# A change to a kernel

A Trainium2 kernel in raw Bass. Each change is traced through the code before it is run; then its result is given, and at the end why.

## The inputs

From the reference program:

~~~python
kernel_name = 'mk_vit_tower_cls_d2_tok_img1024_r4_85040b'
~~~

The reference program's inputs, by name, type and shape:

~~~text
x: float32 [32, 3, 96, 96]
cls_tok: float32 [1, 1, 256]
L0_tok_cls_token: float32 [1, 1, 256]
L0_tok_cls_pos_embedding: float32 [1, 1, 256]
L0_tok_ln1_g: float32 [768]
L0_tok_ln1_b: float32 [768]
L0_tok_W: float32 [768, 256]
L0_tok_bias: float32 [256]
L0_tok_ln2_g: float32 [256]
L0_tok_ln2_b: float32 [256]
L0_attn_w_attn: float32 [768, 256]
L0_attn_w_proj: float32 [256, 256]
L0_ffn_weight: float32 [256, 256]
L0_ffn_aux_weight1: float32 [256, 256]
L0_ffn_aux_weight2: float32 [256, 256]
L0_ffn_bias: float32 [256]
L1_attn_Wq: float32 [256, 256]
L1_attn_bq: float32 [256]
L1_attn_Wk: float32 [256, 256]
L1_attn_bk: float32 [256]
L1_attn_Wv: float32 [256, 256]
L1_attn_bv: float32 [256]
L1_attn_Wo: float32 [256, 256]
L1_attn_bo: float32 [256]
L1_attn_head_mask: float32 [16]
L1_ffn_Wg: float32 [256, 16]
L1_ffn_bg: float32 [16]
L1_ffn_W1: float32 [16, 256, 1024]
L1_ffn_b1: float32 [16, 1024]
L1_ffn_W2: float32 [16, 1024, 256]
L1_ffn_b2: float32 [16, 256]
~~~

## The kernel

This version passes the check below. Parts that the changes do not touch are left out, as marked.

~~~python
import functools
from contextlib import ExitStack
import numpy as np
import concourse.bass as bass
from concourse import mybir
F32 = mybir.dt.float32
BF16 = mybir.dt.bfloat16
U32 = mybir.dt.uint32
ALU = mybir.AluOpType
ACT = mybir.ActivationFunctionType
AX = mybir.AxisListType
NIMG, CH, IMG, PATCH, DIM = 32, 3, 96, 16, 256
HP = IMG // PATCH
SEQ = HP * HP + 2
NTOK = NIMG * SEQ
HEADS, HD = 16, 16
KC = DIM // 128
PC = CH * PATCH * PATCH // 128
TILE_IMGS = 3
TROWS = TILE_IMGS * SEQ
TILES = -(-NIMG // TILE_IMGS)
GROUP_IMGS = 6
GCOLS = GROUP_IMGS * SEQ
GROUPS = -(-NIMG // GROUP_IMGS)
PAIRS = NIMG // 2
PCOLS = 2 * SEQ
BROW = 64
PROWS = BROW + SEQ
HSTART = [0, 3, 6, 9, 12, 13]
VW = HD + 1
EXP, HID = 16, 1024
ROW = 2 * DIM + 2
HC = HID // 128
CAP = -(-NTOK // EXP)
ECOLS = 96
GROWS = 80
XBUF = 1280
XNB = 3
VIMGS = 12
XROWS = 128
XGROUPS = [(0, 1), (1, 2), (2, 4), (4, 7), (7, 11)]
XG = 3
SLOTS = 4
EPS = 1e-5
MAGIC = 12582912.0
NEG = -1.0e30
DROP = 65536.0
TAB = {"ident": 128, "head": 8, "quarter": 4, "block": HEADS, "upto": TROWS, "iota": EXP, "ids": TILES, "pos": DIM}
COLS = {"g1": PC, "be1": PC, "bq": KC, "bk": KC, "bv": KC, "gate": KC * EXP, "b1": EXP * HC}
LIVE_ROWS = ["L0_tok_bias", "L0_ffn_bias", "L1_attn_bo", "L1_ffn_bg", "L1_attn_head_mask"]
def constants():
# ... lines 52 to 58 left out
        at = 2 if h == HEADS - 1 else h % 3
# ... lines 60 to 72 left out
    pos = np.tile(one, (TILE_IMGS, 1)).astype(np.float32)
    parts = {"ident": np.eye(128, dtype=np.float32), "head": head, "quarter": quarter, "block": block, "upto": upto, "iota": iota, "ids": ids, "pos": pos}
    tab = np.zeros((128, sum(TAB.values())), np.float32)
    at = 0
    for name, width in TAB.items():
# ... lines 78 to 83 left out
def score_order(w):
    f, r, i, d = np.meshgrid(np.arange(KC), np.arange(2), np.arange(4), np.arange(HD), indexing="ij")
    return w[..., ((8 * r + 4 * f + i) * HD + d).reshape(-1)]
def by_rows(w):
    return np.ascontiguousarray(w.reshape(-1, 128, w.shape[-1]).transpose(1, 0, 2).reshape(128, -1))
def laid_out(inputs):
# ... lines 90 to 98 left out
    gain, add, cls_pos = [np.zeros((XROWS, DIM), np.float32) for _ in range(3)]
    for a in range(TILE_IMGS):
        at = a * SEQ
# ... lines 102 to 108 left out
    return {
# ... lines 110 to 118 left out
        "in_w1": inputs["L1_ffn_W1"], "in_w2": inputs["L1_ffn_W2"], "in_b2": inputs["L1_ffn_b2"]}
def rows(t):
    return min(TROWS, NTOK - t * TROWS)
def cols(t):
    return slice(t * TROWS, t * TROWS + rows(t))
def gcols(g):
    return slice(g * GCOLS, min((g + 1) * GCOLS, NTOK))
def bc(ap, axis, n):
    v = ap.unsqueeze(axis)
    shape = list(v.shape)
    shape[axis] = n
    return v.to_broadcast(shape)
PAIR, TILE, LAYER, EAGER = 7.41, 13.26, 122.3, 311.95
GOAL = {"xs": -93.1, "cs": -310.0, "bs": -102.8, "asum": 15.0, "qs": -223.3, "fB": -96.3, "fW": 10.1, "wo": 45.6, "bo": -63.5,
# ... lines 133 to 135 left out
COST = {"pe": {"cs": 3.5, "bs": 2.6, "qs": 0.3, "fB": 1.75, "fW": 1.75, "bo": 0.9, "tok": 2.62, "lnt": 0.36, "qk": 3.12, "v": 0.88, "s0": 0.85, "s1": 0.62,
# ... lines 137 to 142 left out
HANDOVER = {"pe": 0.22, "dve": 0.1, "act": 0.12, "pool": 0.12, "sp": 3.0}
ARRIVES = {("pe", "cs"): 6.0, ("pe", "bs"): 6.0, ("dve", "asum"): 10.0, ("dve", "wo"): 25.0, ("pe", "fB"): 22.0}
XARRIVES = [8.5, 11.0, 15.0, 20.0, 26.0]
EMPTIES = {"cs": "dve", "bs": "dve", "qs": "dve", "fB": "act", "fW": "act", "bo": "dve", "tok": "dve", "lnt": "act", "ot": "act", "proj": "dve",
           "ffn": "dve", "log": "dve", "cnt": "dve", "v": "act", "qk": "act"}
STATS = ("xs", "tok", "lns")
def last_pair(t):
    return min((TILE_IMGS * t + TILE_IMGS - 1) // 2, PAIRS - 1)
def needs():
    after = {}
    def step(engine, kind, l, n, *before):
        after[(engine, kind, l, n)] = list(before)
    def pair(engine, kind, m):
        return [(engine, kind) + divmod(m, PAIRS)] if m >= 0 else []
# ... lines 157 to 200 left out
    for m in range(4 * SLOTS):
# ... lines 202 to 242 left out
    after = needs()
    engines = list(COST)
    orders = {e: [] for e in engines}
# ... lines 246 to 248 left out
    norms, stats, uses, xns = [], [], [], []
# ... lines 250 to 259 left out
        before = list(after[s])
# ... lines 261 to 267 left out
        at = max(free[e], ARRIVES.get((e, kind), 0.0))
# ... lines 269 to 279 left out
        at, s, name = min(chosen, key=lambda c: c[0])
# ... lines 281 to 297 left out
def order(engine):
    return plan()[engine]
def tower(nc, i, k, out):
    tasks = order("pe")
    uses = {}
# ... lines 303 to 323 left out
    xbuf = nc.dram_tensor("expert_in", [XBUF, ROW], F32, kind="Internal").ap()
    with ExitStack() as ctx:
        def sb(name, shape, dt=F32):
            return ctx.enter_context(nc.sbuf_tensor(name, shape, dt))
        def sem(name):
            return ctx.enter_context(nc.semaphore(name))
        def carve(arena, sizes):
            at, found = 0, []
            for s in sizes:
                found.append(arena[:, at:at + s])
                at += s
            return found
        early = sb("early", [128, 19584])
# ... lines 337 to 342 left out
        w1s = [s[:, 0:2048].rearrange("p (k n) -> p k n", k=KC) for s in slot]
        w2s = [s[:, 2048:4096].rearrange("p (c n) -> p c n", c=HC) for s in slot]
        mid = sb("mid", [128, 14312])
# ... lines 346 to 348 left out
        P = P_.rearrange("p (b h n) -> p b h n", b=2, h=HEADS)
# ... lines 350 to 356 left out
        xe_, xeT_, hT_, ysb_, b2B_ = carve(mid, [EXP * ROW, EXP * KC * ECOLS, 2 * HC * CAP, 2 * DIM, 2 * DIM])
        xe = xe_.rearrange("p (e n) -> p e n", e=EXP)
        xeT = xeT_.rearrange("p (e k n) -> p e k n", e=EXP, k=KC)
        hT = hT_.rearrange("p (b c n) -> p b c n", b=2, c=HC)
        ysb = ysb_.rearrange("p (b n) -> p b n", b=2)
        b2B = b2B_.rearrange("p (b n) -> p b n", b=2)
        tokens = sb("tokens", [TROWS, TILES, ROW])
# ... lines 364 to 371 left out
        attn0 = sb("attn0", [128, 4 * KC * DIM])
        attn1 = sb("attn1", [128, 4 * KC * DIM])
        qkvT, wqkvT = [w[:, 0:3 * KC * DIM].rearrange("p (k n) -> p k n", k=KC) for w in (attn0, attn1)]
        projT, woT = [w[:, 3 * KC * DIM:4 * KC * DIM].rearrange("p (k n) -> p k n", k=KC) for w in (attn0, attn1)]
        ffnW = sb("ffnW", [128, KC, DIM])
        cols_ = sb("cols", [128, sum(COLS.values())])
        g1, be1, bq, bk, bv, gateW_, b1T = carve(cols_, COLS.values())
        gateW = gateW_.rearrange("p (k n) -> p k n", k=KC)
        tab = sb("tab", [128, sum(TAB.values())])
        ident, headm, quarterm, blockm, upto, iota, ids, addA = carve(tab, TAB.values())
# ... lines 382 to 406 left out
        idf = sb("idf", [TROWS, TILES])
# ... lines 408 to 410 left out
        pos = sb("pos", [TROWS, 2])
        drop = sb("drop", [TROWS, 1])
        base = sb("base", [TROWS, 2])
        sloti = sb("sloti", [TROWS, TILES], U32)
        idx = sb("idx", [CAP, 2], U32)
        bank = [ctx.enter_context(nc.psum_tensor(f"bank{b}", [128, 1024], F32)) for b in range(4)]
# ... lines 417 to 419 left out
        G = [bank[3][:, 0:512], bank[3][:, 512:1024], bank[2][:, 0:512]]
        Hp = [bank[0][:, :].rearrange("p (f n) -> p f n", f=2), bank[1][:, :].rearrange("p (f n) -> p f n", f=2)]
        Yp = [G[2], Op]
# ... lines 423 to 430 left out
        km_ready, vb_ready = sem("km_ready"), sem("vb_ready")
        v_spread = [sem("v_spread0"), sem("v_spread1")]
        s_full, p_ready, p_exp, pt_full, pt_ready = sem("s_full"), sem("p_ready"), sem("p_exp"), sem("pt_full"), sem("pt_ready")
        o_full, on_ready = sem("o_full"), sem("on_ready")
        bo_added, tanh_ready, neg_ready, oh_ready, se_ready = (
            sem("bo_added"), sem("tanh_ready"), sem("neg_ready"), sem("oh_ready"), sem("se_ready"))
        slots_ready, scattered, pad_zero, ohs_ready = sem("slots_ready"), sem("scattered"), sem("pad_zero"), sem("ohs_ready")
        xe_loaded = [sem(f"xe_loaded{j}") for j in range(-(-EXP // XG))]
        xe_full, xe_free = [sem("xe_full0"), sem("xe_full1")], [sem("xe_free0"), sem("xe_free1")]
        w1_here, w2_here = [sem(f"w1_here{s}") for s in range(SLOTS)], [sem(f"w2_here{s}") for s in range(SLOTS)]
        w1_used = [sem(f"w1_used{s}") for s in range(SLOTS)]
        hid_full, hid_act, hid_dve = [[sem(f"{n}{b}") for b in range(2)] for n in ("hid_full", "hid_act", "hid_dve")]
        y_full, y_taken, r_ready, r_stored, b2_here = [[sem(f"{n}{b}") for b in range(2)] for n in ("y_full", "y_taken", "r_ready", "r_stored", "b2_here")]
        stored = sem("stored")
        dve_done, pool_done = sem("dve_done"), sem("pool_done")
        def chain(eng, s):
            count = [0]
            def link(ins):
                count[0] += 1
                ins.then_inc(s, 1)
                eng.wait_ge(s, count[0])
            return link
        def v_spread_count(u):
            return sum(16 * 3 * (rows(v % TILES) // SEQ) for v in range(u % 2, u + 1, 2))
        def v3(image, count):
            at = image % VIMGS
            half = v3a if at < 6 else v3b
            return half[:, at % 6:at % 6 + count, :]
        def g_use(n):
            return n % 3, n // 3
        def emptied(eng, n):
            b, g = g_use(n)
            eng.wait_ge(g_free[b], g + 1)
        def half_w1(queue, s, e, half):
            queue.dma_start(w1s[s][:, half, :], i["in_w1"][e, half * 128:(half + 1) * 128, :].rearrange("e p n -> p (e n)")).then_inc(w1_here[s], 16)
        def half_w2(queue, s, e, half):
            at = slice(half * HC // 2, (half + 1) * HC // 2)
            queue.dma_start(w2s[s][:, at, :], i["in_w2"][e, half * HID // 2:(half + 1) * HID // 2, :].rearrange("e (c p) n -> p (e c) n", p=128)).then_inc(w2_here[s], 16)
        first_loads = [(load, s, half) for s in range(SLOTS) for load in (half_w1, half_w2) for half in range(2)]
        out_rows = out.rearrange("b s n -> (b s) n")
        block = ctx.enter_context(nc.Block())
        @block.sync
        def _(sp):
            def by_feature(j):
                t0, t1 = XGROUPS[j]
                sp.dma_start(xT_[:, t0 * PC * TROWS:t1 * PC * TROWS], i["in_xf"][:, t0 * PC * TROWS:t1 * PC * TROWS]).then_inc(l_xf[j], 16)
            sp.dma_start(tokW.rearrange("p k n -> p (k n)"), i["in_tokw"]).then_inc(l_tokw, 16)
            by_feature(0)
            sp.dma_start(attn0[:, :], i["in_attn0"]).then_inc(l_attn0, 16)
            by_feature(1)
            by_feature(2)
            sp.dma_start(maskb[:, :], k["k_mask"]).then_inc(l_mask, 16)
            by_feature(3)
            by_feature(4)
            sp.dma_start(temp_[:, 0:3 * KC * DIM], i["in_ffn0"]).then_inc(l_ffn0, 16)
            sp.dma_start(attn1[:, :], i["in_attn1"]).then_inc(l_attn1, 16)
            sp.dma_start(xbuf.rearrange("(p r) n -> p (r n)", p=128), k["k_empty"]).then_inc(l_zero, 16)
            for kind, l, n in order("sp"):
                m = l * TILES + n + 1
                first = 2 * PAIRS * l + TILE_IMGS * n
                count = rows(n) // SEQ
                emptied(sp, uses[(kind, l, n)])
                if m == 3:
                    emptied(sp, uses[("fW", 0, 0)])
                if first + count > VIMGS:
                    sp.wait_ge(vb_ready, (first + count - 1 - VIMGS) // 2 + 1)
                for a in range(count):
                    for j in range(3):
                        sp.dma_start(v3(first + a, 1)[j * SEQ:(j + 1) * SEQ, 0, :], vt[a * SEQ:(a + 1) * SEQ, (m - 1) % 2, :]).then_inc(v_spread[(m - 1) % 2], 16)
            for t in range(TILES):
                emptied(sp, uses[("proj", 1, t)])
                sp.dma_start(out_rows[cols(t), :], h[0:rows(t), t, :]).then_inc(stored, 16)
            sp.wait_ge(scattered, 16 * TILES)
            for e in range(0, EXP, 2):
                sp.dma_start(xe[0:GROWS, e, :], xbuf[e * CAP:e * CAP + GROWS, :]).then_inc(xe_loaded[e // XG], 16)
            with sp.Fori(1, EXP // SLOTS) as it:
                for s in range(SLOTS):
                    sp.wait_ge(w1_used[s], it)
                    for half in range(2):
                        half_w1(sp, s, bass.ds(it * SLOTS + s, 1), half)
                    sp.wait_ge(y_full[s % 2], it * (SLOTS // 2) + s // 2 - 1)
                    for half in range(2):
                        half_w2(sp, s, bass.ds(it * SLOTS + s, 1), half)
        @block.gpsimd
        def _(pool):
# ... lines 516 to 529 left out
            for kind, l, n in order("pool"):
# ... lines 531 to 568 left out
                elif kind == "scat":
# ... lines 570 to 572 left out
                    eng.indirect_dma_start(out=xbuf[0:NTOK, :], out_offset=bass.IndirectOffsetOnAxis(ap=sloti[0:r, n:n + 1], axis=0),
                                           in_=tokens[0:r, n, :], in_offset=None, bounds_check=NTOK - 1, oob_is_err=False).then_inc(scattered, 16)
            pool.wait_ge(o_full, 2 * PAIRS)
            eng.memset(xeT[:, :, :, CAP:ECOLS], 0.0).then_inc(pad_zero, 1)
            for b in range(2):
                pool.dma_start(b2B[0:CAP, b, :], i["in_b2"][b, :].partition_broadcast(CAP)).then_inc(b2_here[b], 16)
            pool.wait_ge(stored, 16 * TILES)
            def results(b):
                eng.indirect_dma_start(out=out_rows, out_offset=bass.IndirectOffsetOnAxis(ap=idx[:, b:b + 1], axis=0), in_=ysb[0:CAP, b, :],
                                       in_offset=None, bounds_check=NTOK - 1, oob_is_err=False).then_inc(r_stored[b], 16)
            with pool.Fori(0, EXP // 2 - 1) as it:
                for b in range(2):
                    pool.wait_ge(r_ready[b], it + 1)
                    pool.dma_start(b2B[0:CAP, b, :], i["in_b2"][bass.ds(it * 2 + b + 2, 1), :].rearrange("e n -> (e n)").partition_broadcast(CAP)
                                   ).then_inc(b2_here[b], 16)
                    results(b)
            for b in range(2):
                pool.wait_ge(r_ready[b], EXP // 2)
                results(b)
            for b in range(2):
                pool.wait_ge(r_stored[b], 16 * EXP // 2)
        @block.tensor
        def _(pe):
            mm, tr = nc.tensor.matmul, nc.tensor.transpose
            def take(n):
                b, m = g_use(n)
                if m:
                    pe.wait_ge(g_free[b], m)
                return G[b], g_full[b]
# ... lines 602 to 749 left out
            def transpose(j):
                pe.wait_ge(xe_loaded[j], 16 * min(XG, EXP - XG * j))
                if j >= 2:
                    pe.wait_ge(xe_free[j % 2], j // 2)
                for e in range(XG * j, min(XG * j + XG, EXP)):
                    for kc in range(KC):
                        at = ((e - XG * j) * KC + kc) * CAP
                        ins = tr(G[j % 2][:, at:at + CAP], xe[0:CAP, e, DIM + kc * 128:DIM + kc * 128 + 128], ident[0:CAP, 0:CAP])
                ins.then_inc(xe_full[j % 2], 1)
            def transposed(j):
                pe.wait_ge(xe_free[j % 2], j // 2 + 1)
# ... lines 761 to 763 left out
            transpose(1)
            pe.wait_ge(pad_zero, 1)
            def experts(it, first=False):
                for s in range(SLOTS):
                    b = s % 2
                    if first and s % XG == 0:
                        transposed(s // XG)
                    pe.wait_ge(w1_here[s], it * 32 + 32)
                    if not first or s >= 2:
                        pe.wait_ge(hid_act[b], it * 2 + s // 2)
                        pe.wait_ge(hid_dve[b], it * 2 + s // 2)
                    for c in range(HC):
                        for kc in range(KC):
                            ins = mm(Hp[b][:, c // 4, (c % 4) * ECOLS:(c % 4 + 1) * ECOLS], w1s[s][:, kc, c * 128:c * 128 + 128],
                                     xeT[:, bass.ds(it * SLOTS + s, 1), kc, :].rearrange("p e n -> p (e n)"), start=kc == 0, stop=kc == KC - 1)
                        if c == HC // 2 - 1:
                            ins.then_inc(hid_full[b], 1)
                    ins.then_inc(hid_full[b], 1)
                    pe.wait_ge(w2_here[s], it * 32 + 32)
                    if not first or s >= 2:
                        pe.wait_ge(y_taken[b], it * 2 + s // 2)
                    for c in range(HC):
                        if c == 0:
                            pe.wait_ge(hid_act[b], it * 2 + s // 2 + 1)
                        if c == HC // 2:
                            pe.wait_ge(hid_dve[b], it * 2 + s // 2 + 1)
                        ins = mm(Yp[b][0:CAP, 0:DIM], hT[:, b, c, :], w2s[s][:, c, :], start=c == 0, stop=c == HC - 1)
                        if c == 0:
                            ins.then_inc(w1_used[s], 1)
                    ins.then_inc(y_full[b], 1)
                    if first and s < 2:
                        transpose(2 * s + 2)
                        transpose(2 * s + 3)
            experts(0, first=True)
            for j in range(2, 6):
                transposed(j)
            with pe.Fori(1, EXP // SLOTS) as it:
                experts(it)
        @block.scalar
        def _(act):
            eng = nc.scalar
            def by_token(j):
                t0, t1 = XGROUPS[j]
                act.dma_start(xt_[:, t0 * PC * 128:t1 * PC * 128], i["in_xt"][:, t0 * PC * 128:t1 * PC * 128]).then_inc(l_xt[j], 16)
# ... lines 808 to 817 left out
            for kind, l, n in order("act"):
# ... lines 819 to 861 left out
                elif kind == "w":
                    if n == 0:
                        emptied(act, uses[("tok", 0, TILES - 1)])
                    load, s, half = first_loads[n]
                    load(act, s, slice(s, s + 1), half)
                elif kind == "log":
# ... lines 868 to 870 left out
                    eng.activation(ex[0:rows(n), :], lg[0:rows(n), n % 2, :], ACT.Exp, bias=nmx[0:rows(n), n % 2:n % 2 + 1],
                                   accum_out=se[0:rows(n), n:n + 1]).then_inc(se_ready, 1)
            act.wait_ge(scattered, 16 * TILES)
            for e in range(1, EXP, 2):
                act.dma_start(xe[0:GROWS, e, :], xbuf[e * CAP:e * CAP + GROWS, :]).then_inc(xe_loaded[e // XG], 16)
            def empty_group(j):
                act.wait_ge(xe_full[j % 2], j // 2 + 1)
                ne = min(XG, EXP - XG * j)
                eng.copy(xeT[:, XG * j:XG * j + ne, :, 0:CAP], G[j % 2][:, 0:ne * KC * CAP].rearrange("p (e k n) -> p e k n", k=KC, n=CAP)).then_inc(xe_free[j % 2], 1)
            empty_group(0)
            def hidden(it, first=False):
                for b in range(2):
                    act.wait_ge(hid_full[b], it * 2 + 1)
                    if not first:
                        act.wait_ge(y_full[b], it)
                    for c in range(HC // 2):
                        ins = eng.activation(hT[:, b, c, :], Hp[b][:, 0, c * ECOLS:c * ECOLS + CAP], ACT.Relu, bias=b1T[:, bass.ds((it * 2 + b) * HC + c, 1)])
                    ins.then_inc(hid_act[b], 1)
                    if first:
                        empty_group(2 * b + 2)
            hidden(0, first=True)
            with act.Fori(1, EXP // 2) as it:
                hidden(it)
        @block.vector
        def _(dve):
# ... lines 896 to 898 left out
            def stats(src, r, j):
                q = normed[0] % 2
                normed[0] += 1
                if normed[0] > 2:
                    dve.wait_ge(mv_ready, sum(normed) - 2)
                link(eng.bn_stats(st[0:r, q, :], src))
                eng.bn_aggr(mv[0:r, j, :], st[0:r, q, :]).then_inc(mv_ready, 1)
            done = {}
            for kind, l, n in order("dve"):
# ... lines 908 to 1016 left out
                elif kind == "log":
# ... lines 1018 to 1028 left out
                    eng.tensor_scalar(base[0:r, q:q + 1], idf[0:r, n:n + 1], float(CAP), -1.0, ALU.mult, ALU.add)
                elif kind == "cnt":
# ... lines 1031 to 1040 left out
                    link(eng.tensor_scalar(drop[0:r, :], pos[0:r, q:q + 1], CAP + 0.5, DROP, ALU.is_gt, ALU.mult))
                    eng.scalar_tensor_tensor(out=sloti[0:r, n:n + 1], in0=pos[0:r, q:q + 1], scalar=drop[0:r, :], in1=base[0:r, q:q + 1],
                                             op0=ALU.add, op1=ALU.add).then_inc(slots_ready, 1)
            def empty_group(j):
                dve.wait_ge(xe_full[j % 2], j // 2 + 1)
                ne = min(XG, EXP - XG * j)
                eng.tensor_copy(xeT[:, XG * j:XG * j + ne, :, 0:CAP], G[j % 2][:, 0:ne * KC * CAP].rearrange("p (e k n) -> p e k n", k=KC, n=CAP)).then_inc(xe_free[j % 2], 1)
            empty_group(1)
            def hidden(it, first=False):
                for b in range(2):
                    dve.wait_ge(hid_full[b], it * 2 + 2)
                    if not first:
                        dve.wait_ge(y_full[b], it)
                    for c in range(HC // 2, HC):
                        ins = eng.tensor_scalar(hT[:, b, c, :], Hp[b][:, 1, (c - 4) * ECOLS:(c - 4) * ECOLS + CAP], b1T[:, bass.ds((it * 2 + b) * HC + c, 1)], 0.0,
                                                ALU.add, ALU.max)
                    ins.then_inc(hid_dve[b], 1)
                    dve.wait_ge(y_full[b], it + 1)
                    dve.wait_ge(b2_here[b], it * 16 + 16)
                    if not first:
                        dve.wait_ge(r_stored[b], it * 16)
                    e = it * 2 + b
                    slots = xe[0:CAP, bass.ds(e, 1), :].rearrange("p e n -> p (e n)")
                    eng.tensor_tensor(ysb[0:CAP, b, :], Yp[b][0:CAP, 0:DIM], b2B[0:CAP, b, :], ALU.add).then_inc(y_taken[b], 1)
                    dve.wait_ge(y_taken[b], it + 1)
                    eng.scalar_tensor_tensor(out=ysb[0:CAP, b, :], in0=ysb[0:CAP, b, :], scalar=slots[:, 2 * DIM + 1:ROW], in1=slots[:, 0:DIM], op0=ALU.mult, op1=ALU.add)
                    eng.tensor_copy(idx[:, b:b + 1], slots[:, 2 * DIM:2 * DIM + 1]).then_inc(r_ready[b], 1)
                    if first:
                        empty_group(2 * b + 3)
            hidden(0, first=True)
            with dve.Fori(1, EXP // 2) as it:
                hidden(it)
def kernel(**inputs):
    import numpy as _np
    import concourse.bacc as _bacc
    from concourse.bass_utils import run_bass_kernel_spmd as _run
    nc = _bacc.Bacc("TRN2", target_bir_lowering=False, num_devices=1)
    arrays, args, tables = {}, {}, {}
    for name, a in laid_out({n: _np.asarray(a) for n, a in inputs.items()}).items():
        arrays[name] = a = _np.ascontiguousarray(a)
        args[name] = nc.dram_tensor(name, a.shape, mybir.dt.from_np(a.dtype), kind="ExternalInput").ap()
    for name, a in constants().items():
        arrays[name] = a
        tables[name] = nc.dram_tensor(name, a.shape, mybir.dt.from_np(a.dtype), kind="ExternalInput").ap()
    out = nc.dram_tensor("out", (NIMG, SEQ, DIM), F32, kind="ExternalOutput").ap()
    tower(nc, args, tables, out)
    r = _run(nc, [arrays], core_ids=[0])
    return r.results[0]["out"]
~~~

## The check

Each version is built for the chip and then run in the instruction-level simulator with its race detector on. The run must end, and the outputs must be finite and agree with the reference within bounds. A version can fail by a data race, a semaphore race, a deadlock, NaN or inf, wrong values, a read of memory that it has not written, or a refusal by the build. The simulator fills memory that was never written with NaN and refuses most reads of bytes that still belong to an earlier tile.

## Change 1, to the kernel above

~~~diff
--- before.py
+++ after.py
@@ -32,14 +32,15 @@
 ROW = 2 * DIM + 2
 HC = HID // 128
 CAP = -(-NTOK // EXP)
-ECOLS = 96
-GROWS = 80
-XBUF = 1280
+MAIN, LATE = 64, 32
+ECOLS = MAIN + LATE
+XTILES = EXP * ECOLS // 128
+XBUF = XTILES * 128
+W2_SLOTS, H_SLOTS = 6, 6
 XNB = 3
 VIMGS = 12
 XROWS = 128
 XGROUPS = [(0, 1), (1, 2), (2, 4), (4, 7), (7, 11)]
-XG = 3
 SLOTS = 4
 EPS = 1e-5
 MAGIC = 12582912.0
@@ -116,13 +117,18 @@
             column("L0_tok_ln1_g", PC), column("L0_tok_ln1_b", PC), qk_bias("L1_attn_bq"), qk_bias("L1_attn_bk"), column("L1_attn_bv", KC),
             by_rows(inputs["L1_ffn_Wg"]), inputs["L1_ffn_b1"].reshape(EXP * HC, 128).T], 1)),
         "in_live": row(LIVE_ROWS), "in_gain": gain, "in_table": np.concatenate([add, cls_pos], 1),
-        "in_w1": inputs["L1_ffn_W1"], "in_w2": inputs["L1_ffn_W2"], "in_b2": inputs["L1_ffn_b2"]}
+        "in_w1": inputs["L1_ffn_W1"], "in_w2": inputs["L1_ffn_W2"],
+        "in_b2": np.concatenate([np.repeat(inputs["L1_ffn_b2"].reshape(-1, 128 // n, DIM), n, 1).transpose(1, 0, 2).reshape(128, -1) for n in (MAIN, LATE)], 1)}
 def rows(t):
     return min(TROWS, NTOK - t * TROWS)
 def cols(t):
     return slice(t * TROWS, t * TROWS + rows(t))
 def gcols(g):
     return slice(g * GCOLS, min((g + 1) * GCOLS, NTOK))
+def pair_tile(p):
+    return p + (p + 1) // 2
+def late_tile(g):
+    return 3 * g + 1
 def bc(ap, axis, n):
     v = ap.unsqueeze(axis)
     shape = list(v.shape)
@@ -198,6 +204,7 @@
         step("dve", "cnt", 0, t, ("pe", "cnt", 0, t), ("act", "log", 0, t))
         step("pool", "cnt", 0, t, ("dve", "log", 0, t), *([("dve", "cnt", 0, t - 1)] if t else []))
         step("pool", "scat", 0, t, ("dve", "cnt", 0, t))
+    step("act", "w", 0, 4 * SLOTS, ("pe", "proj", 0, TILES - 1))
     for m in range(4 * SLOTS):
         step("act", "w", 0, m, ("dve", "tok", 0, TILES - 1))
     for l in range(2):
@@ -354,12 +361,10 @@
         table = kT_[:, 0:2 * DIM]
         gain = sb("gain", [128, DIM])
         g2B = gain[0:TROWS, :]
-        xe_, xeT_, hT_, ysb_, b2B_ = carve(mid, [EXP * ROW, EXP * KC * ECOLS, 2 * HC * CAP, 2 * DIM, 2 * DIM])
-        xe = xe_.rearrange("p (e n) -> p e n", e=EXP)
+        xe_, xeT_, hT_ = carve(mid, [XTILES * ROW, EXP * KC * ECOLS, H_SLOTS * HC * ECOLS])
+        xe = xe_.rearrange("p (t n) -> p t n", t=XTILES)
         xeT = xeT_.rearrange("p (e k n) -> p e k n", e=EXP, k=KC)
-        hT = hT_.rearrange("p (b c n) -> p b c n", b=2, c=HC)
-        ysb = ysb_.rearrange("p (b n) -> p b n", b=2)
-        b2B = b2B_.rearrange("p (b n) -> p b n", b=2)
+        hT = hT_.rearrange("p (b c n) -> p b c n", b=H_SLOTS, c=HC)
         tokens = sb("tokens", [TROWS, TILES, ROW])
         h, xnd = tokens[:, :, 0:DIM], tokens[:, :, DIM:2 * DIM]
         ids = sb("ids", [TROWS, TILES])
@@ -373,6 +378,9 @@
         attn1 = sb("attn1", [128, 4 * KC * DIM])
         qkvT, wqkvT = [w[:, 0:3 * KC * DIM].rearrange("p (k n) -> p k n", k=KC) for w in (attn0, attn1)]
         projT, woT = [w[:, 3 * KC * DIM:4 * KC * DIM].rearrange("p (k n) -> p k n", k=KC) for w in (attn0, attn1)]
+        w2s += [w.rearrange("p (c n) -> p c n", c=HC) for w in (early[:, 4096 * SLOTS:4096 * SLOTS + 2048], attn1[:, :])]
+        b2_late = early[:, 4096 * SLOTS + 2048:4096 * SLOTS + 2048 + EXP * LATE // 128 * DIM]
+        b2_pair = attn0[:, :]
         ffnW = sb("ffnW", [128, KC, DIM])
         cols_ = sb("cols", [128, sum(COLS.values())])
         g1, be1, bq, bk, bv, gateW_, b1T = carve(cols_, COLS.values())
@@ -411,8 +419,10 @@
         pos = sb("pos", [TROWS, 2])
         drop = sb("drop", [TROWS, 1])
         base = sb("base", [TROWS, 2])
+        shift = sb("shift", [TROWS, 2])
+        late = sb("late", [TROWS, 1])
         sloti = sb("sloti", [TROWS, TILES], U32)
-        idx = sb("idx", [CAP, 2], U32)
+        idx = sb("idx", [128, XTILES], U32)
         bank = [ctx.enter_context(nc.psum_tensor(f"bank{b}", [128, 1024], F32)) for b in range(4)]
         Sp = bank[0][:, :].rearrange("p (f n) -> p f n", f=2)
         PTp = bank[1][:, :].rearrange("p (f n) -> p f n", f=2)
@@ -435,12 +445,12 @@
         bo_added, tanh_ready, neg_ready, oh_ready, se_ready = (
             sem("bo_added"), sem("tanh_ready"), sem("neg_ready"), sem("oh_ready"), sem("se_ready"))
         slots_ready, scattered, pad_zero, ohs_ready = sem("slots_ready"), sem("scattered"), sem("pad_zero"), sem("ohs_ready")
-        xe_loaded = [sem(f"xe_loaded{j}") for j in range(-(-EXP // XG))]
-        xe_full, xe_free = [sem("xe_full0"), sem("xe_full1")], [sem("xe_free0"), sem("xe_free1")]
-        w1_here, w2_here = [sem(f"w1_here{s}") for s in range(SLOTS)], [sem(f"w2_here{s}") for s in range(SLOTS)]
-        w1_used = [sem(f"w1_used{s}") for s in range(SLOTS)]
+        xe_loaded = [sem(f"xe_loaded{t}") for t in range(XTILES)]
+        xe_turned, pair_taken, late_taken = sem("xe_turned"), sem("pair_taken"), sem("late_taken")
+        w1_here, w2_here = [sem(f"w1_here{s}") for s in range(SLOTS)], [sem(f"w2_here{s}") for s in range(W2_SLOTS)]
         hid_full, hid_act, hid_dve = [[sem(f"{n}{b}") for b in range(2)] for n in ("hid_full", "hid_act", "hid_dve")]
-        y_full, y_taken, r_ready, r_stored, b2_here = [[sem(f"{n}{b}") for b in range(2)] for n in ("y_full", "y_taken", "r_ready", "r_stored", "b2_here")]
+        pair_full, late_full, pair_summed, late_summed = sem("pair_full"), sem("late_full"), sem("pair_summed"), sem("late_summed")
+        b2_here, r_stored = [sem("b2_pair_here"), sem("b2_late_here")], sem("r_stored")
         stored = sem("stored")
         dve_done, pool_done = sem("dve_done"), sem("pool_done")
         def chain(eng, s):
@@ -462,12 +472,13 @@
             b, g = g_use(n)
             eng.wait_ge(g_free[b], g + 1)
         def half_w1(queue, s, e, half):
-            queue.dma_start(w1s[s][:, half, :], i["in_w1"][e, half * 128:(half + 1) * 128, :].rearrange("e p n -> p (e n)")).then_inc(w1_here[s], 16)
+            queue.dma_start(w1s[s][:, half, :], i["in_w1"][e, half * 128:(half + 1) * 128, :]).then_inc(w1_here[s], 16)
         def half_w2(queue, s, e, half):
             at = slice(half * HC // 2, (half + 1) * HC // 2)
-            queue.dma_start(w2s[s][:, at, :], i["in_w2"][e, half * HID // 2:(half + 1) * HID // 2, :].rearrange("e (c p) n -> p (e c) n", p=128)).then_inc(w2_here[s], 16)
+            queue.dma_start(w2s[s][:, at, :], i["in_w2"][e, half * HID // 2:(half + 1) * HID // 2, :].rearrange("(c p) n -> p c n", p=128)).then_inc(w2_here[s], 16)
         first_loads = [(load, s, half) for s in range(SLOTS) for load in (half_w1, half_w2) for half in range(2)]
         out_rows = out.rearrange("b s n -> (b s) n")
+        xrow = {pair_tile(p): p for p in range(EXP // 2)} | {late_tile(g): EXP // 2 + g for g in range(EXP // 4)}
         block = ctx.enter_context(nc.Block())
         @block.sync
         def _(sp):
@@ -501,16 +512,26 @@
                 emptied(sp, uses[("proj", 1, t)])
                 sp.dma_start(out_rows[cols(t), :], h[0:rows(t), t, :]).then_inc(stored, 16)
             sp.wait_ge(scattered, 16 * TILES)
-            for e in range(0, EXP, 2):
-                sp.dma_start(xe[0:GROWS, e, :], xbuf[e * CAP:e * CAP + GROWS, :]).then_inc(xe_loaded[e // XG], 16)
-            with sp.Fori(1, EXP // SLOTS) as it:
-                for s in range(SLOTS):
-                    sp.wait_ge(w1_used[s], it)
-                    for half in range(2):
-                        half_w1(sp, s, bass.ds(it * SLOTS + s, 1), half)
-                    sp.wait_ge(y_full[s % 2], it * (SLOTS // 2) + s // 2 - 1)
-                    for half in range(2):
-                        half_w2(sp, s, bass.ds(it * SLOTS + s, 1), half)
+            for t in range(0, XTILES, 2):
+                sp.dma_start(xe[:, t, :], xbuf[128 * xrow[t]:128 * xrow[t] + 128, :]).then_inc(xe_loaded[t], 16)
+            def second(e):
+                for half in range(2):
+                    half_w2(sp, e % W2_SLOTS, e, half)
+            sp.wait_ge(vb_ready, 2 * PAIRS)
+            second(4)
+            second(5)
+            sp.dma_start(b2_late, i["in_b2"][:, EXP * MAIN // 128 * DIM:]).then_inc(b2_here[1], 16)
+            for e in range(EXP - SLOTS):
+                sp.wait_ge(hid_full[e % 2], e // 2 * 2 + 2)
+                for half in range(2):
+                    half_w1(sp, e % SLOTS, e + SLOTS, half)
+                if e >= 4 and e % 4 == 0:
+                    sp.wait_ge(late_full, e // 4)
+                    for n in range(e + 2, e + 6):
+                        second(n)
+            sp.wait_ge(late_full, 3)
+            second(14)
+            second(15)
         @block.gpsimd
         def _(pool):
             link = chain(pool, pool_done)
@@ -570,27 +591,18 @@
                     r = rows(n)
                     pool.wait_ge(slots_ready, n + 1)
                     pool.wait_ge(l_zero, 16)
-                    eng.indirect_dma_start(out=xbuf[0:NTOK, :], out_offset=bass.IndirectOffsetOnAxis(ap=sloti[0:r, n:n + 1], axis=0),
-                                           in_=tokens[0:r, n, :], in_offset=None, bounds_check=NTOK - 1, oob_is_err=False).then_inc(scattered, 16)
-            pool.wait_ge(o_full, 2 * PAIRS)
-            eng.memset(xeT[:, :, :, CAP:ECOLS], 0.0).then_inc(pad_zero, 1)
-            for b in range(2):
-                pool.dma_start(b2B[0:CAP, b, :], i["in_b2"][b, :].partition_broadcast(CAP)).then_inc(b2_here[b], 16)
+                    eng.indirect_dma_start(out=xbuf, out_offset=bass.IndirectOffsetOnAxis(ap=sloti[0:r, n:n + 1], axis=0),
+                                           in_=tokens[0:r, n, :], in_offset=None, bounds_check=XBUF - 1, oob_is_err=False).then_inc(scattered, 16)
             pool.wait_ge(stored, 16 * TILES)
-            def results(b):
-                eng.indirect_dma_start(out=out_rows, out_offset=bass.IndirectOffsetOnAxis(ap=idx[:, b:b + 1], axis=0), in_=ysb[0:CAP, b, :],
-                                       in_offset=None, bounds_check=NTOK - 1, oob_is_err=False).then_inc(r_stored[b], 16)
-            with pool.Fori(0, EXP // 2 - 1) as it:
-                for b in range(2):
-                    pool.wait_ge(r_ready[b], it + 1)
-                    pool.dma_start(b2B[0:CAP, b, :], i["in_b2"][bass.ds(it * 2 + b + 2, 1), :].rearrange("e n -> (e n)").partition_broadcast(CAP)
-                                   ).then_inc(b2_here[b], 16)
-                    results(b)
-            for b in range(2):
-                pool.wait_ge(r_ready[b], EXP // 2)
-                results(b)
-            for b in range(2):
-                pool.wait_ge(r_stored[b], 16 * EXP // 2)
+            def results(t, summed, n):
+                pool.wait_ge(summed, n)
+                eng.indirect_dma_start(out=out_rows, out_offset=bass.IndirectOffsetOnAxis(ap=idx[:, t:t + 1], axis=0), in_=xe[:, t, 0:DIM],
+                                       in_offset=None, bounds_check=NTOK - 1, oob_is_err=False).then_inc(r_stored, 16)
+            for g in range(EXP // 4):
+                results(pair_tile(2 * g), pair_summed, 2 * g + 1)
+                results(pair_tile(2 * g + 1), pair_summed, 2 * g + 2)
+                results(late_tile(g), late_summed, g + 1)
+            pool.wait_ge(r_stored, 16 * XTILES)
         @block.tensor
         def _(pe):
             mm, tr = nc.tensor.matmul, nc.tensor.transpose
@@ -748,57 +760,60 @@
                         ins = mm(ps[0:r, 0:EXP], ones[0:TROWS, 0:r], ohs[:, n % 2, :], start=False, stop=True)
                     ins.then_inc(full, 1)
             def transpose(j):
-                pe.wait_ge(xe_loaded[j], 16 * min(XG, EXP - XG * j))
                 if j >= 2:
-                    pe.wait_ge(xe_free[j % 2], j // 2)
-                for e in range(XG * j, min(XG * j + XG, EXP)):
+                    pe.wait_ge(pair_taken, j - 1)
+                    pe.wait_ge(late_taken, (j - 2) // 2 + 1)
+                for x, t in enumerate([pair_tile(j)] + [late_tile(j // 2)] * (j % 2 == 0)):
+                    pe.wait_ge(xe_loaded[t], 16)
                     for kc in range(KC):
-                        at = ((e - XG * j) * KC + kc) * CAP
-                        ins = tr(G[j % 2][:, at:at + CAP], xe[0:CAP, e, DIM + kc * 128:DIM + kc * 128 + 128], ident[0:CAP, 0:CAP])
-                ins.then_inc(xe_full[j % 2], 1)
-            def transposed(j):
-                pe.wait_ge(xe_free[j % 2], j // 2 + 1)
+                        ins = tr(G[j % 2][:, (x * KC + kc) * 128:(x * KC + kc + 1) * 128], xe[:, t, DIM + kc * 128:DIM + kc * 128 + 128], ident)
+                ins.then_inc(xe_turned, 1)
+            def first_half(e):
+                b = e % 2
+                pe.wait_ge(pair_taken, e // 2 + 1)
+                pe.wait_ge(late_taken, e // 4 + 1)
+                pe.wait_ge(w1_here[e % SLOTS], 32 * (e // SLOTS + 1))
+                if e >= 2:
+                    pe.wait_ge(hid_act[b], e // 2)
+                    pe.wait_ge(hid_dve[b], e // 2)
+                for c in range(HC):
+                    for kc in range(KC):
+                        ins = mm(Hp[b][:, c // 4, (c % 4) * ECOLS:(c % 4 + 1) * ECOLS], w1s[e % SLOTS][:, kc, c * 128:c * 128 + 128], xeT[:, e, kc, :],
+                                 start=kc == 0, stop=kc == KC - 1)
+                    if c % 4 == 3:
+                        ins.then_inc(hid_full[b], 1)
+            def second_half(experts, ps, width, at):
+                for e in experts:
+                    pe.wait_ge(w2_here[e % W2_SLOTS], 32 * (e // W2_SLOTS + 1))
+                    pe.wait_ge(hid_act[e % 2], e // 2 + 1)
+                    pe.wait_ge(hid_dve[e % 2], e // 2 + 1)
+                for c in range(HC):
+                    for a, e in enumerate(experts):
+                        ins = mm(ps[a * width:(a + 1) * width, 0:DIM], hT[:, e % H_SLOTS, c, at:at + width], w2s[e % W2_SLOTS][:, c, :], start=c == 0, stop=c == HC - 1)
+                return ins
+            def pair(p):
+                if p >= 2:
+                    pe.wait_ge(pair_summed, p - 1)
+                second_half((2 * p, 2 * p + 1), Yp[p % 2], MAIN, 0).then_inc(pair_full, 1)
+            def lates(g):
+                pe.wait_ge(pair_taken, EXP // 2)
+                if g >= 2:
+                    pe.wait_ge(late_summed, g - 1)
+                second_half(range(4 * g, 4 * g + 4), G[g % 2], LATE, MAIN).then_inc(late_full, 1)
             for use in last_uses:
                 emptied(pe, use)
             transpose(0)
-            transpose(1)
-            pe.wait_ge(pad_zero, 1)
-            def experts(it, first=False):
-                for s in range(SLOTS):
-                    b = s % 2
-                    if first and s % XG == 0:
-                        transposed(s // XG)
-                    pe.wait_ge(w1_here[s], it * 32 + 32)
-                    if not first or s >= 2:
-                        pe.wait_ge(hid_act[b], it * 2 + s // 2)
-                        pe.wait_ge(hid_dve[b], it * 2 + s // 2)
-                    for c in range(HC):
-                        for kc in range(KC):
-                            ins = mm(Hp[b][:, c // 4, (c % 4) * ECOLS:(c % 4 + 1) * ECOLS], w1s[s][:, kc, c * 128:c * 128 + 128],
-                                     xeT[:, bass.ds(it * SLOTS + s, 1), kc, :].rearrange("p e n -> p (e n)"), start=kc == 0, stop=kc == KC - 1)
-                        if c == HC // 2 - 1:
-                            ins.then_inc(hid_full[b], 1)
-                    ins.then_inc(hid_full[b], 1)
-                    pe.wait_ge(w2_here[s], it * 32 + 32)
-                    if not first or s >= 2:
-                        pe.wait_ge(y_taken[b], it * 2 + s // 2)
-                    for c in range(HC):
-                        if c == 0:
-                            pe.wait_ge(hid_act[b], it * 2 + s // 2 + 1)
-                        if c == HC // 2:
-                            pe.wait_ge(hid_dve[b], it * 2 + s // 2 + 1)
-                        ins = mm(Yp[b][0:CAP, 0:DIM], hT[:, b, c, :], w2s[s][:, c, :], start=c == 0, stop=c == HC - 1)
-                        if c == 0:
-                            ins.then_inc(w1_used[s], 1)
-                    ins.then_inc(y_full[b], 1)
-                    if first and s < 2:
-                        transpose(2 * s + 2)
-                        transpose(2 * s + 3)
-            experts(0, first=True)
-            for j in range(2, 6):
-                transposed(j)
-            with pe.Fori(1, EXP // SLOTS) as it:
-                experts(it)
+            for e in range(EXP):
+                first_half(e)
+                for j in (2 * e + 1, 2 * e + 2):
+                    if j < EXP // 2:
+                        transpose(j)
+                if e >= 2 and e % 2 == 0:
+                    pair(e // 2 - 1)
+                if e >= 4 and e % 4 == 0:
+                    lates(e // 4 - 1)
+            pair(EXP // 2 - 1)
+            lates(EXP // 4 - 1)
         @block.scalar
         def _(act):
             eng = nc.scalar
@@ -862,8 +877,12 @@
                 elif kind == "w":
                     if n == 0:
                         emptied(act, uses[("tok", 0, TILES - 1)])
-                    load, s, half = first_loads[n]
-                    load(act, s, slice(s, s + 1), half)
+                    if n < len(first_loads):
+                        load, s, half = first_loads[n]
+                        load(act, s, s, half)
+                    else:
+                        emptied(act, uses[("proj", 0, TILES - 1)])
+                        act.dma_start(b2_pair, i["in_b2"][:, 0:EXP * MAIN // 128 * DIM]).then_inc(b2_here[0], 16)
                 elif kind == "log":
                     act.wait_ge(neg_ready, n + 1)
                     if n:
@@ -871,26 +890,23 @@
                     eng.activation(ex[0:rows(n), :], lg[0:rows(n), n % 2, :], ACT.Exp, bias=nmx[0:rows(n), n % 2:n % 2 + 1],
                                    accum_out=se[0:rows(n), n:n + 1]).then_inc(se_ready, 1)
             act.wait_ge(scattered, 16 * TILES)
-            for e in range(1, EXP, 2):
-                act.dma_start(xe[0:GROWS, e, :], xbuf[e * CAP:e * CAP + GROWS, :]).then_inc(xe_loaded[e // XG], 16)
-            def empty_group(j):
-                act.wait_ge(xe_full[j % 2], j // 2 + 1)
-                ne = min(XG, EXP - XG * j)
-                eng.copy(xeT[:, XG * j:XG * j + ne, :, 0:CAP], G[j % 2][:, 0:ne * KC * CAP].rearrange("p (e k n) -> p e k n", k=KC, n=CAP)).then_inc(xe_free[j % 2], 1)
-            empty_group(0)
-            def hidden(it, first=False):
-                for b in range(2):
-                    act.wait_ge(hid_full[b], it * 2 + 1)
-                    if not first:
-                        act.wait_ge(y_full[b], it)
-                    for c in range(HC // 2):
-                        ins = eng.activation(hT[:, b, c, :], Hp[b][:, 0, c * ECOLS:c * ECOLS + CAP], ACT.Relu, bias=b1T[:, bass.ds((it * 2 + b) * HC + c, 1)])
-                    ins.then_inc(hid_act[b], 1)
-                    if first:
-                        empty_group(2 * b + 2)
-            hidden(0, first=True)
-            with act.Fori(1, EXP // 2) as it:
-                hidden(it)
+            for t in range(1, XTILES, 2):
+                act.dma_start(xe[:, t, :], xbuf[128 * xrow[t]:128 * xrow[t] + 128, :]).then_inc(xe_loaded[t], 16)
+            def take_pair(j):
+                act.wait_ge(xe_turned, j + 1)
+                eng.copy(xeT[:, 2 * j:2 * j + 2, :, 0:MAIN].rearrange("p e k n -> p k e n"),
+                         G[j % 2][:, 0:KC * 128].rearrange("p (k e n) -> p k e n", k=KC, e=2)).then_inc(pair_taken, 1)
+            take_pair(0)
+            for e in range(EXP):
+                act.wait_ge(hid_full[e % 2], e // 2 * 2 + 1)
+                if e >= H_SLOTS:
+                    act.wait_ge(late_full, (e - H_SLOTS) // 4 + 1)
+                for c in range(HC // 2):
+                    ins = eng.activation(hT[:, e % H_SLOTS, c, :], Hp[e % 2][:, 0, c * ECOLS:(c + 1) * ECOLS], ACT.Relu, bias=b1T[:, e * HC + c:e * HC + c + 1])
+                ins.then_inc(hid_act[e % 2], 1)
+                for j in (2 * e + 1, 2 * e + 2):
+                    if j < EXP // 2:
+                        take_pair(j)
         @block.vector
         def _(dve):
             link = chain(dve, dve_done)
@@ -1026,7 +1042,8 @@
                     link(eng.max_index(ti[0:r, q, :], top[0:r, q, :], lg[0:r, q, :]))
                     link(eng.tensor_copy(idf[0:r, n:n + 1], ti[0:r, q, 0:1]))
                     eng.tensor_scalar(oh[0:r, n, :], iota[0:r, :], idf[0:r, n:n + 1], None, ALU.is_equal).then_inc(oh_ready, 1)
-                    eng.tensor_scalar(base[0:r, q:q + 1], idf[0:r, n:n + 1], float(CAP), -1.0, ALU.mult, ALU.add)
+                    eng.tensor_scalar(base[0:r, q:q + 1], idf[0:r, n:n + 1], float(MAIN), -1.0, ALU.mult, ALU.add)
+                    eng.tensor_scalar(shift[0:r, q:q + 1], idf[0:r, n:n + 1], float(LATE - MAIN), float(EXP * MAIN - MAIN), ALU.mult, ALU.add)
                 elif kind == "cnt":
                     q = n % 2
                     dve.wait_ge(se_ready, n + 1)
@@ -1038,38 +1055,50 @@
                     eng.tensor_tensor(ohc[0:r, :], oh[0:r, n, :], G[b][0:r, 0:EXP], ALU.mult).then_inc(g_free[b], 1)
                     dve.wait_ge(g_free[b], g + 1)
                     link(eng.tensor_reduce(pos[0:r, q:q + 1], ohc[0:r, :], AX.X, ALU.add))
-                    link(eng.tensor_scalar(drop[0:r, :], pos[0:r, q:q + 1], CAP + 0.5, DROP, ALU.is_gt, ALU.mult))
-                    eng.scalar_tensor_tensor(out=sloti[0:r, n:n + 1], in0=pos[0:r, q:q + 1], scalar=drop[0:r, :], in1=base[0:r, q:q + 1],
+                    eng.tensor_scalar(drop[0:r, :], pos[0:r, q:q + 1], CAP + 0.5, DROP, ALU.is_gt, ALU.mult)
+                    eng.tensor_scalar(late[0:r, :], pos[0:r, q:q + 1], MAIN + 0.5, shift[0:r, q:q + 1], ALU.is_gt, ALU.mult)
+                    link(eng.tensor_tensor(base[0:r, q:q + 1], base[0:r, q:q + 1], pos[0:r, q:q + 1], ALU.add))
+                    eng.scalar_tensor_tensor(out=sloti[0:r, n:n + 1], in0=late[0:r, :], scalar=drop[0:r, :], in1=base[0:r, q:q + 1],
                                              op0=ALU.add, op1=ALU.add).then_inc(slots_ready, 1)
-            def empty_group(j):
-                dve.wait_ge(xe_full[j % 2], j // 2 + 1)
-                ne = min(XG, EXP - XG * j)
-                eng.tensor_copy(xeT[:, XG * j:XG * j + ne, :, 0:CAP], G[j % 2][:, 0:ne * KC * CAP].rearrange("p (e k n) -> p e k n", k=KC, n=CAP)).then_inc(xe_free[j % 2], 1)
-            empty_group(1)
-            def hidden(it, first=False):
-                for b in range(2):
-                    dve.wait_ge(hid_full[b], it * 2 + 2)
-                    if not first:
-                        dve.wait_ge(y_full[b], it)
-                    for c in range(HC // 2, HC):
-                        ins = eng.tensor_scalar(hT[:, b, c, :], Hp[b][:, 1, (c - 4) * ECOLS:(c - 4) * ECOLS + CAP], b1T[:, bass.ds((it * 2 + b) * HC + c, 1)], 0.0,
-                                                ALU.add, ALU.max)
-                    ins.then_inc(hid_dve[b], 1)
-                    dve.wait_ge(y_full[b], it + 1)
-                    dve.wait_ge(b2_here[b], it * 16 + 16)
-                    if not first:
-                        dve.wait_ge(r_stored[b], it * 16)
-                    e = it * 2 + b
-                    slots = xe[0:CAP, bass.ds(e, 1), :].rearrange("p e n -> p (e n)")
-                    eng.tensor_tensor(ysb[0:CAP, b, :], Yp[b][0:CAP, 0:DIM], b2B[0:CAP, b, :], ALU.add).then_inc(y_taken[b], 1)
-                    dve.wait_ge(y_taken[b], it + 1)
-                    eng.scalar_tensor_tensor(out=ysb[0:CAP, b, :], in0=ysb[0:CAP, b, :], scalar=slots[:, 2 * DIM + 1:ROW], in1=slots[:, 0:DIM], op0=ALU.mult, op1=ALU.add)
-                    eng.tensor_copy(idx[:, b:b + 1], slots[:, 2 * DIM:2 * DIM + 1]).then_inc(r_ready[b], 1)
-                    if first:
-                        empty_group(2 * b + 3)
-            hidden(0, first=True)
-            with dve.Fori(1, EXP // 2) as it:
-                hidden(it)
+            def take_late(g):
+                dve.wait_ge(xe_turned, 2 * g + 1)
+                eng.tensor_copy(xeT[:, 4 * g:4 * g + 4, :, MAIN:ECOLS].rearrange("p e k n -> p k e n"),
+                                G[0][:, KC * 128:2 * KC * 128].rearrange("p (k e n) -> p k e n", k=KC, e=4)).then_inc(late_taken, 1)
+            def residual(t, b2):
+                dve.wait_ge(xe_loaded[t], 16)
+                eng.tensor_copy(idx[:, t:t + 1], xe[:, t, 2 * DIM:2 * DIM + 1])
+                link(eng.scalar_tensor_tensor(out=xe[:, t, 0:DIM], in0=b2, scalar=xe[:, t, 2 * DIM + 1:ROW], in1=xe[:, t, 0:DIM], op0=ALU.mult, op1=ALU.add))
+            def result(t, ps, summed):
+                ins = eng.scalar_tensor_tensor(out=xe[:, t, 0:DIM], in0=ps[:, 0:DIM], scalar=xe[:, t, 2 * DIM + 1:ROW], in1=xe[:, t, 0:DIM], op0=ALU.mult, op1=ALU.add)
+                ins.then_inc(summed, 1)
+            def pair(p):
+                dve.wait_ge(pair_full, p + 1)
+                result(pair_tile(p), Yp[p % 2], pair_summed)
+            def lates(g):
+                dve.wait_ge(late_full, g + 1)
+                result(late_tile(g), G[g % 2], late_summed)
+            take_late(0)
+            for e in range(EXP):
+                dve.wait_ge(hid_full[e % 2], e // 2 * 2 + 2)
+                if e >= H_SLOTS:
+                    dve.wait_ge(late_full, (e - H_SLOTS) // 4 + 1)
+                for c in range(HC // 2, HC):
+                    ins = eng.tensor_scalar(hT[:, e % H_SLOTS, c, :], Hp[e % 2][:, 1, (c - 4) * ECOLS:(c - 3) * ECOLS], b1T[:, e * HC + c:e * HC + c + 1], 0.0, ALU.add, ALU.max)
+                ins.then_inc(hid_dve[e % 2], 1)
+                if e < EXP // 4 - 1:
+                    take_late(e + 1)
+                if e % 2 == 1:
+                    dve.wait_ge(b2_here[0], 16)
+                    residual(pair_tile(e // 2), b2_pair[:, e // 2 * DIM:(e // 2 + 1) * DIM])
+                if e % 4 == 3:
+                    dve.wait_ge(b2_here[1], 16)
+                    residual(late_tile(e // 4), b2_late[:, e // 4 * DIM:(e // 4 + 1) * DIM])
+                if e >= 2 and e % 2 == 0:
+                    pair(e // 2 - 1)
+                if e >= 4 and e % 4 == 0:
+                    lates(e // 4 - 1)
+            pair(EXP // 2 - 1)
+            lates(EXP // 4 - 1)
 def kernel(**inputs):
     import numpy as _np
     import concourse.bacc as _bacc
~~~

### Trace

1. Hunks in order.
- Constants: MAIN 64, LATE 32, ECOLS 96, XTILES 12, XBUF 1536, W2_SLOTS and H_SLOTS 6.
- Host: `in_b2` replicated by rows; `pair_tile`, `late_tile`.
- `needs`: step act "w" 16.
- `mid` re-carved; `w2s` gains tail of `early` and `attn1`; `b2_late` in `early`; `b2_pair` on `attn0`.
- `shift`, `late`, `idx` [128, 12].
- Semaphores replaced; w1/w2 loaders take integer experts.
- SP: tile loads, unrolled weight loads.
- Pool: scatter bound XBUF-1; pad memset and b2 loads removed; results from `xe`.
- PE: whole-tile transposes, pair and late second halves.
- ACT, DVE: six hT slots, take_pair/take_late, residual, result, slot arithmetic.

2. Space. XTILES = 16·96/128 = 12. `mid`: 12·514 + 16·2·96 + 6·8·96 = 6168 + 3072 + 4608 = 13848, within 14312. `early`: 16384 + 2048 + 1024 = 19456, within 19584. `attn0` and `attn1` hold 4·2·256 = 2048, exactly one w2 set or 8·256 of biases. All fit.

3. Slot numbers. CAP = 76 and pos counts from 1. For pos ≤ 64 the slot is 64e - 1 + pos. For pos 65, `shift` = -32e + 960 gives 64e - 1 + 65 - 32e + 960 = 1024 + 32e. That is the first late row of expert e; pos 76 is its twelfth of 32. Above 76, `drop` pushes past XBUF-1 and the row is skipped. `drop`, `late` and `base` precede the last `link`, which orders them before `sloti`. `shift` comes from the log step, with linked instructions between. Values agree.

4. Tiles. pair_tile(0..7) = 0,2,3,5,6,8,9,11 and late_tile(0..3) = 1,4,7,10: twelve distinct. `xrow` sends pair p to rows 128p and late g to 1024 + 128g, matching step 3. `in_b2` repeats each bias 64 or 32 times in that partition order: 2048 columns, then 1024. `k_empty` and its use of XBUF are in left-out `constants`; nothing is guessed.

5. Is `xeT` fully written without the pad memset? `take_pair` writes columns 0:64 and `take_late` 64:96 of every expert; `first_half(e)` waits `pair_taken` e//2+1 and `late_taken` e//4+1. For e=15: 8 and 4. So every column has a writer before its read.

6. PE order by hand.
- transpose(0); first_half(0) waits 1 and 1; transpose(1); transpose(2) waits pair_taken 1, late_taken 1.
- e=1: transpose(3) waits 2, 1; transpose(4) waits 3, 2. ACT gives take_pair 1,2 after hidden 0; DVE gives take_late(1) after hidden 0 at xe_turned 3. Met.
- e=2: transpose(6) waits 5, 3: ACT gives 3,4 after hidden 1, DVE take_late(2) at xe_turned 5. Then pair(0).
- e=4: first_half(4), pair(1), lates(0) waiting pair_taken 8; ACT gives take_pair(7) after hidden 3.
- e=6: ACT and DVE wait late_full 1, already issued. e=10 asks 2 (lates(1) at e=8); e=14 asks 3 (lates(2) at e=12). No cycle on PE, ACT or DVE.

7. Does lates(0) write G[0] before DVE has copied late tile 3 out of it? `pair_taken` does not cover that. `second_half` waits `hid_dve[1]` ≥ 2, raised by hidden 3, which DVE issues after take_late(3), strict FIFO. Closed. lates(1) writes G[1], covered by pair_taken 8; later ones wait `late_summed`.

8. Weights. w1: SP waits `hid_full[e % 2]` at e//2·2+2, so all first-half matmuls of e are done before e+4 lands; PE asks 32·(e//4+1). w2: late_full 1 admits 6..9 into slots 0..3, late_full 2 admits 10..13 into slots 4,5,0,1 (experts 4..7 finished by lates(1)), late_full 3 admits 14,15 into slots 2,3 (experts 8,9). Pairs precede their lates on PE. Before e=8, the only `late_full` count SP blocks on is 1; pair(3), lates(1) then have experts 6,7. No deadlock.

9. Reused buffers. Slots 4, 5 and `b2_late` load after every proj 1 was emptied, all scatters and vb_ready 32, so attention is over. `b2_pair` waits for proj 0's last release before covering `attn0`. Whether plan can place w 16 ahead of an ACT step DVE needs first lies in left-out `plan`; not settled here.

10. PSUM groups. pair writes partitions 0-63 and 64-127; lates write four quadrants, starts 0/32/64/96. The groups interleave over c in one bank, but the PSUM page of the Trainium skill makes zero regions per bank × quadrant, so no `start` clears a neighbour. The tensor engine page allows a column tile starting at 96. Yp[0] is G[2] and Yp[1] is Op; pair(p) waits pair_summed p-1.

11. Same bank, two readers: on xe_turned 1 ACT reads G[0] columns 0:256 and DVE reads 256:512, one 2 KiB bank, unordered. The Trainium skill's PSUM page counts read against read by two engines as a collision on silicon. As a memory race, both only read, bytes are disjoint, and transpose(2) waits both counts before writing. Whether the detector counts read-read bank sharing stays open; it is the main exposure to a race verdict.

12. Results. residual waits xe_loaded and b2_here, writes `xe` columns 0:256, and is linked; transposes read 256:512 of that tile, disjoint. residual(pair 0) at e=1 precedes pair(0) at e=2; late 0 at e=3 precedes lates(0) at e=4. `result` has one PSUM input, legal. Pool waits pair_summed or late_summed, after the idx copy in DVE order, and ends on 16·12.

13. Weighing: arithmetic, slots, counts and ordering close. The riskiest new access is take_late beside take_pair on G[0]; the write side is closed by `pe.wait_ge(late_taken, (j - 2) // 2 + 1)`, while the read-read bank sharing is the remaining doubt, followed by the left-out plan. The forecast is a pass, with a race on bank sharing as the alternative.

Verdict before the run: it passes the check (chance of passing: 69 in 100).

### Result

The version failed with a data race.

~~~text
PsumBankConflict: PSUM bank conflict (core 0): Activation READ(bank3) and the earlier DVE READ(bank3) both use PSUM bank 6, partitions 0-31, and nothing orders them: the earlier instruction is DVE instruction #583 and engine Activation is only synchronized with DVE instructions through #582.
Prior Instruction I-5742 : DVE TensorCopy wait:S[xe_turned]>=1 out=[dt.float32@mid_set+6232:[[14312, 128], [96, 2], [192, 4], [1, 32]]] in=[dt.float32@bank3_set+256:[[1024, 128], [1, 256]]]  update:S[late_taken]++1
Current Instruction I-4348 : ACT TensorCopy wait:S[xe_turned]>=1 out=[dt.float32@mid_set+6168:[[14312, 128], [96, 2], [192, 2], [1, 64]]] in=[dt.float32@bank3_set:[[1024, 128], [1, 256]]]  update:S[pair_taken]++1
~~~

## Trying a fix

Step 11 found it: Activation I-4348 (`take_pair(0)`) and DVE I-5742, #583 (`take_late(0)`), both released by `xe_turned` 1, read bank 6. All four g repeat this. `take_late(g)` must wait for `pair_taken` 2g+1; ACT then gains no wait.

~~~diff
--- before.py
+++ after.py
@@ -1063,4 +1063,5 @@
             def take_late(g):
                 dve.wait_ge(xe_turned, 2 * g + 1)
+                dve.wait_ge(pair_taken, 2 * g + 1)
                 eng.tensor_copy(xeT[:, 4 * g:4 * g + 4, :, MAIN:ECOLS].rearrange("p e k n -> p k e n"),
                                 G[0][:, KC * 128:2 * KC * 128].rearrange("p (k e n) -> p k e n", k=KC, e=4)).then_inc(late_taken, 1)
~~~

`take_pair(2g)` now finishes before `take_late(g)` reads; transpose(2g+2) already waits for both. The four counts are 1, 3, 5 and 7. ACT reaches take_pair(2g) after hidden g-1, and transpose(2g) needs only `late_taken` g, so no cycle arises. Odd pairs read G[1], another bank. The main risk is a later fault that the first one hid, in the second halves or the final scatters, whose counts close by hand. Chance of passing: 85 in 100.

The patched version passed the check.

The run confirms that the wait on `pair_taken` ends the conflict; it was not run on a chip. The patch cures the fault and gives up the overlap of the two `G[0]` copies in each group. No other printed place needs it. The forecast's "transpose(2g) needs only `late_taken` g" is false: from g = 1 it also waits for `pair_taken` 2g-1, and every transpose waits for `xe_loaded`; still no cycle forms.

## Why change 1 failed

Two engines may not use one bank and quadrant at once, reads against reads and disjoint columns included: the check reports it, and the Trainium skill's PSUM page agrees. It measured an error status and wrong data for such pairs, so on a chip overlapping reads could do the same here. For the copies into `xeT` the first kernel had one reader per `G` bank: its ACT `empty_group` took even j and its DVE one odd j.

The trace in hindsight. Step 11 found the place and left it open because "both only read, bytes are disjoint". Disjoint bytes were taken to excuse it, although the page that the step cites counts such reads as a collision, and the check's races include bank conflicts. Step 13 quoted `pe.wait_ge(late_taken, (j - 2) // 2 + 1)` as closing the write side; that line orders the later PE write, not the two readers.

Step 13 then ranked the sharing below a pass as a remaining doubt, although nothing but the common `xe_turned` wait stands before the two copies. Step 7 holds: `lates(0)` cannot overtake `take_late(3)`, so the one wait added in `take_late` was enough for the patched version to pass.

To carry over. When a change lets two engines read the same quadrant of one PSUM bank, look for a wait that orders the readers; the collision rule goes by bank and quadrant, so disjoint columns and read-only access close nothing.
